# A change to a kernel

A Trainium2 kernel in Tile. Each change is traced through the code before it is run; then its result is given, and at the end why.

## The inputs

From the reference program:

~~~python
kernel_name = 'mk_macaron_d1_jaxref_r8_867f2d'
_drawn_inputs = setup_inputs
def setup_inputs(seed: int=0):
    np.random.seed(seed)
    _w = jnp.asarray
    def _L0_attn_setup():
        import jax, jax.numpy as jnp
        import numpy as np
        B, L, D = (2, 256, 128)
        H, HD = (16, 64)
        LD = 32
        key = jax.random.key(seed)
        ks = jax.random.split(key, 6)
        s = lambda fan_in: 1.0 / np.sqrt(fan_in)
        x_bld = jax.random.normal(ks[0], (B, L, D), dtype=jnp.float32)
        Wq = jax.random.normal(ks[1], (D, H, HD), dtype=jnp.float32) * s(D)
        Wkv_down = jax.random.normal(ks[2], (D, LD), dtype=jnp.float32) * s(D)
        Wk_up = jax.random.normal(ks[3], (LD, H, HD), dtype=jnp.float32) * s(LD)
        Wv_up = jax.random.normal(ks[4], (LD, H, HD), dtype=jnp.float32) * s(LD)
        Wout = jax.random.normal(ks[5], (H, HD, D), dtype=jnp.float32) * s(H * HD)
        return {'x_bld': x_bld, 'Wq': Wq, 'Wkv_down': Wkv_down, 'Wk_up': Wk_up, 'Wv_up': Wv_up, 'Wout': Wout}
    _L0_attn_in = _L0_attn_setup()
    def _L0_ffn_setup():
        import jax, jax.numpy as jnp
        import numpy as np
        INT4_QMAX = 7.0
        def simulate_quantize_int4(w):
            scale = jnp.max(jnp.abs(w)) / INT4_QMAX
            q = jnp.clip(jnp.round(w / scale), -8.0, 7.0)
            return q * scale
        key = jax.random.key(seed)
        k_x, k_w, k_bias, k_a, k_b = jax.random.split(key, 5)
        d_in, features, rank = (128, 128, 16)
        x = jax.random.normal(k_x, (4, 1024, d_in), dtype=jnp.float32)
        kernel = jax.random.normal(k_w, (d_in, features), dtype=jnp.float32)
        bias = jax.random.normal(k_bias, (features,), dtype=jnp.float32)
        a = jax.random.normal(k_a, (d_in, rank), dtype=jnp.float32) * (1.0 / np.sqrt(d_in))
        b = jax.random.normal(k_b, (rank, features), dtype=jnp.float32) * 0.01
        return {'x': x, 'kernel': kernel, 'bias': bias, 'a': a, 'b': b}
    _L0_ffn_in = _L0_ffn_setup()
    _d = {'L0_attn_x_bld': _L0_attn_in['x_bld'], 'L0_attn_Wq': _L0_attn_in['Wq'], 'L0_attn_Wkv_down': _L0_attn_in['Wkv_down'], 'L0_attn_Wk_up': _L0_attn_in['Wk_up'], 'L0_attn_Wv_up': _L0_attn_in['Wv_up'], 'L0_attn_Wout': _L0_attn_in['Wout'], 'L0_ffn_kernel': _L0_ffn_in['kernel'], 'L0_ffn_bias': _L0_ffn_in['bias'], 'L0_ffn_a': _L0_ffn_in['a'], 'L0_ffn_b': _L0_ffn_in['b']}
    _x0 = _d['L0_attn_x_bld']
    _d['L0_attn_x_bld'] = jax.random.normal(jax.random.fold_in(jax.random.key(seed), 1), (16, 512, 128), dtype=_x0.dtype)
    del _x0
    return _d
def setup_inputs(seed=0):
    import zlib
    import numpy as np
    out = dict(_drawn_inputs(seed))
    spreads = {}
    factors = {'L0_ffn_a': 8.0, 'L0_ffn_b': 8.0}
    for name, (base, spread) in spreads.items():
        noise = np.random.default_rng([zlib.crc32(name.encode()), seed]).standard_normal(out[name].shape)
        drawn = base * np.exp(spread * noise) if base else spread * noise
        out[name] = jnp.asarray(drawn.astype(out[name].dtype))
    for name, factor in factors.items():
        out[name] = (out[name] * factor).astype(out[name].dtype)
    return out
~~~

## The kernel

This version passes the check below.

~~~python
from contextlib import ExitStack
import concourse.bass as bass
import concourse.tile as tile
from concourse import bass_isa, mybir
from concourse.bass import ts
from concourse.masks import make_causal_mask, make_identity
from concourse._compat import with_exitstack
F32 = mybir.dt.float32
BF16 = mybir.dt.bfloat16
AF = mybir.ActivationFunctionType
ALU = mybir.AluOpType
AX = mybir.AxisListType
PSUM = bass.MemoryType.PSUM
P = 128
EPS = 1e-5
MASK = -1e30
ROUND = 12582912.0
@with_exitstack
def macaron_kernel(
    ctx: ExitStack,
    tc: tile.TileContext,
    x: bass.AP,
    wq_t: bass.AP,
    wkv: bass.AP,
    wk_t: bass.AP,
    wv_t: bass.AP,
    wout: bass.AP,
    ffn_w: bass.AP,
    ffn_bias: bass.AP,
    ffn_a_t: bass.AP,
    ffn_b: bass.AP,
    out: bass.AP,
):
    nc = tc.nc
    B, L, D = x.shape
    LD = wkv.shape[1]
    R = ffn_b.shape[0]
    HD = 64
    H = wq_t.shape[0] // HD
    NT = L // P
    NW = H * HD // P
    HG = P // LD
    NG = H // HG
    assert D == P and NT * P == L and L <= 512 and HG == 4 and H % HG == 0
    scale = HD**-0.5
    assert scale == 0.125
    const = ctx.enter_context(tc.tile_pool(name="const", bufs=1))
    small = ctx.enter_context(tc.tile_pool(name="small", bufs=6))
    io = ctx.enter_context(tc.tile_pool(name="io", bufs=3))
    act2 = ctx.enter_context(tc.tile_pool(name="act2", bufs=2))
    probs = ctx.enter_context(tc.tile_pool(name="probs", bufs=2))
    dram = ctx.enter_context(tc.tile_pool(name="dram", bufs=4, space=bass.MemoryType.DRAM))
    ps_s = ctx.enter_context(tc.tile_pool(name="ps_s", bufs=2, space=PSUM))
    ps_t = ctx.enter_context(tc.tile_pool(name="ps_t", bufs=1, space=PSUM))
    ps_o = ctx.enter_context(tc.tile_pool(name="ps_o", bufs=1, space=PSUM))
    ps_m = ctx.enter_context(tc.tile_pool(name="ps_m", bufs=1, space=PSUM))
    ctx.enter_context(tc.manual_schedule())
    nc.scalar.preload_act_table_set("natural_log_exp_and_others")
    def load_x(b):
        x_sb = io.tile([P, NT, D], F32, tag="x", name=f"x_{b}")
        nc.sync.dma_start(x_sb, x[b].rearrange("(t p) d -> p t d", p=P))
        return x_sb
    xs = {0: load_x(0)}
    w_sb = const.tile([P, D], F32, tag="w_sb", name="w_sb")
    nc.scalar.dma_start(w_sb, ffn_w)
    a_sb = const.tile([R, D], F32, tag="a_sb", name="a_sb")
    nc.scalar.dma_start(a_sb, ffn_a_t)
    b_sb = const.tile([R, D], F32, tag="b_sb", name="b_sb")
    nc.scalar.dma_start(b_sb, ffn_b)
    bias_sb = const.tile([P, D], F32, tag="bias_sb", name="bias_sb")
    nc.scalar.dma_start(bias_sb, ffn_bias.partition_broadcast(P))
    wkv_sb = const.tile([P, LD], F32, tag="wkv_sb", name="wkv_sb")
    nc.scalar.dma_start(wkv_sb, wkv)
    def load_heads(src, n, name):
        t = const.tile([P, NW, n], F32, tag=name, name=name)
        nc.sync.dma_start(t, src.rearrange("(t p) n -> p t n", p=P))
        return t
    wq_sb = load_heads(wq_t, D, "wq_sb")
    wk_sb = load_heads(wk_t, LD, "wk_sb")
    xs[1] = load_x(1)
    wv_sb = load_heads(wv_t, LD, "wv_sb")
    wo_sb = load_heads(wout, D, "wo_sb")
    ident = const.tile([P, P], F32, tag="ident", name="ident")
    make_identity(nc, ident)
    ones_b = const.tile([P, P], BF16, tag="ones_b", name="ones_b")
    nc.vector.memset(ones_b, 1.0)
    ones_f = const.tile([P, P], F32, tag="ones_f", name="ones_f")
    nc.vector.memset(ones_f, 1.0)
    terms = []
    for k in range(2):
        t3 = const.tile([P, NT, P], BF16, tag=f"terms{k}", name=f"terms{k}")
        nc.vector.memset(t3, 0.0)
        terms.append(t3)
    ident_b = const.tile([P, P], BF16, tag="ident_b", name="ident_b")
    nc.vector.tensor_copy(ident_b, ident)
    eye_b = const.tile([P, LD], BF16, tag="eye_b", name="eye_b")
    for h in range(HG):
        rows = slice(h * LD, (h + 1) * LD)
        nc.vector.tensor_copy(eye_b[rows, :], ident[rows, ts(h, LD)])
    eye2_b = const.tile([P, 2, LD], BF16, tag="eye2_b", name="eye2_b")
    for k in range(2):
        nc.vector.tensor_copy(eye2_b[:, k, :], eye_b)
    mask_w = const.tile([P, NT, P], BF16, tag="mask_w", name="mask_w")
    nc.gpsimd.memset(mask_w, 0.0)
    def masks():
        for h in range(HG):
            rows = slice(h * LD, (h + 1) * LD)
            nc.gpsimd.affine_select(
                mask_w[rows, :, :], mask_w[rows, :, :], pattern=[[-LD, NT], [1, P]],
                compare_op=ALU.is_ge, fill=MASK, base=0, channel_multiplier=-1,
            )
    idle = ps_o.tile([P, 512], F32, tag="o", name="idle")
    def keep_clock(n):
        for _ in range(n):
            nc.tensor.matmul(idle[:, :P], lhsT=ident, rhs=ident, start=True, stop=True)
    def split(v, n, name):
        c = const.tile([P, n], F32, tag=f"{name}_c", name=f"{name}_c")
        hi = const.tile([P, n], F32, tag=f"{name}_hi", name=f"{name}_hi")
        lo = const.tile([P, n], F32, tag=f"{name}_lo", name=f"{name}_lo")
        nc.vector.tensor_scalar(c, v, 4097.0, None, ALU.mult)
        nc.vector.tensor_tensor(hi, c, v, ALU.subtract)
        nc.vector.tensor_tensor(hi, c, hi, ALU.subtract)
        nc.vector.tensor_tensor(lo, v, hi, ALU.subtract)
        return hi, lo
    def divisor(den, name):
        rden = const.tile([P, 1], F32, tag=f"{name}_r", name=f"{name}_r")
        nc.vector.reciprocal(rden, den)
        nden = const.tile([P, 1], F32, tag=f"{name}_n", name=f"{name}_n")
        nc.vector.tensor_scalar(nden, den, -1.0, None, ALU.mult)
        return (rden, *split(nden, 1, f"{name}_sd"))
    def divide(num, den, n, name):
        rden, d_hi, d_lo = den
        q = const.tile([P, n], F32, tag=f"{name}_q", name=f"{name}_q")
        nc.vector.tensor_scalar(q, num, rden, None, ALU.mult)
        q_hi, q_lo = split(q, n, f"{name}_sq")
        rest = const.tile([P, n], F32, tag=f"{name}_e", name=f"{name}_e")
        nc.vector.scalar_tensor_tensor(rest, q_hi, d_hi, num, ALU.mult, ALU.add)
        nc.vector.scalar_tensor_tensor(rest, q_hi, d_lo, rest, ALU.mult, ALU.add)
        nc.vector.scalar_tensor_tensor(rest, q_lo, d_hi, rest, ALU.mult, ALU.add)
        nc.vector.scalar_tensor_tensor(rest, q_lo, d_lo, rest, ALU.mult, ALU.add)
        nc.vector.scalar_tensor_tensor(q, rest, rden, q, ALU.mult, ALU.add)
        return q
    seven = const.tile([P, 1], F32, tag="seven", name="seven")
    nc.vector.memset(seven, 7.0)
    seven = divisor(seven, "qs")
    w_eff = const.tile([P, D], F32, tag="w_eff", name="w_eff")
    def largest_weight():
        wmax = const.tile([P, 1], F32, tag="wmax", name="wmax")
        nc.vector.tensor_reduce(wmax, w_sb, AX.X, ALU.max, apply_absolute_value=True)
        tp = ps_m.tile([P, 512], F32, tag="m", name="wmax_t")
        nc.tensor.transpose(tp[:1, :P], wmax, ident)
        top = const.tile([1, 1], F32, tag="wtop", name="wtop")
        nc.vector.tensor_reduce(top, tp[:1, :P], AX.X, ALU.max)
        row = const.tile([1, P], F32, tag="wrow", name="wrow")
        nc.vector.tensor_scalar(row, ones_f[:1, :], top, None, ALU.mult)
        tp = ps_m.tile([P, 512], F32, tag="m", name="wrow_t")
        nc.tensor.transpose(tp[:, :1], row, ident[:1, :1])
        wmax_all = const.tile([P, 1], F32, tag="wmax_all", name="wmax_all")
        nc.vector.tensor_copy(wmax_all, tp[:, :1])
        return wmax_all
    def quantised(qscale, ab):
        quant = divide(w_sb, divisor(qscale, "qw"), D, "qw")
        nc.vector.tensor_scalar(quant, quant, ROUND, -ROUND, ALU.add, ALU.add)
        nc.vector.tensor_scalar(quant, quant, 7.0, -8.0, ALU.min, ALU.max)
        nc.vector.tensor_scalar(quant, quant, qscale, None, ALU.mult)
        nc.vector.tensor_tensor(w_eff, ab[:, :D], quant, ALU.add)
        nc.vector.tensor_scalar(w_eff, w_eff, 0.5, None, ALU.mult)
    wqk = const.tile([P, NW, 2, LD], F32, tag="wqk", name="wqk")
    wqk_flat = wqk.rearrange("p t r c -> p (t r c)")
    wqk_ps = ps_s.tile([P, 2, 512], F32, tag="sx", name="wqk_ps")
    def query_weights():
        for t in range(NW):
            for r in range(2):
                rows = slice(r * HD, (r + 1) * HD)
                nc.tensor.matmul(
                    wqk_ps[:, r, ts(t, LD)], lhsT=wq_sb[rows, t, :], rhs=wk_sb[rows, t, :],
                    start=True, stop=True,
                )
    def query_weights_out():
        for r in range(2):
            nc.vector.tensor_scalar(
                wqk[:, :, r, :],
                wqk_ps[:, r, : NW * LD].rearrange("p (t c) -> p t c", c=LD),
                scale, None, ALU.mult,
            )
    wvo = const.tile([P, NG, D], F32, tag="wvo", name="wvo")
    def value_weights():
        for r in range(2):
            rows = slice(r * HD, (r + 1) * HD)
            acc = ps_m.tile([P, 512], F32, tag="m", name=f"wvo_ps{r}")
            for g in range(NG):
                for j in range(r, HG, 2):
                    nc.tensor.matmul(
                        acc[ts(j, LD), ts(g, D)], lhsT=wv_sb[rows, (g * HG + j) // 2, :],
                        rhs=wo_sb[rows, (g * HG + j) // 2, :], start=True, stop=True,
                    )
            for j in range(r, HG, 2):
                nc.vector.tensor_copy(
                    wvo[ts(j, LD), :, :], acc[ts(j, LD), : NG * D].rearrange("p (g d) -> p g d", d=D)
                )
            yield
    wkv4 = const.tile([P, HG, LD], F32, tag="wkv4", name="wkv4")
    wkv4_flat = wkv4.rearrange("p j c -> p (j c)")
    def latent_weights():
        for j in range(HG):
            nc.vector.tensor_copy(wkv4[:, j, :], wkv_sb)
    bias_bc = bias_sb.unsqueeze(1).to_broadcast([P, NT, D])
    def ln_stats(src, name, st, blocks):
        if "stats" not in st:
            st["stats"] = small.tile([P, NT, nc.vector.BN_STATS_DIM], F32, tag="stats", name=f"st_{name}")
            st["mv"] = small.tile([P, NT, 2], F32, tag="mv", name=f"mv_{name}")
        for t in blocks:
            nc.vector.bn_stats(st["stats"][:, t, :], src[:, t, :])
        for t in blocks:
            nc.vector.bn_aggr(st["mv"][:, t, :], st["stats"][:, t, :])
        if blocks[-1] == NT - 1:
            st["v"] = small.tile([P, NT], F32, tag="v", name=f"v_{name}")
            nc.vector.tensor_scalar(st["v"], st["mv"][:, :, 1], EPS, 1.0, ALU.add, ALU.mult)
    def ln_rstd(name, st):
        y = st["y"] = small.tile([P, NT], F32, tag="y", name=f"y_{name}")
        nc.scalar.activation(y, st["v"], AF.Ln)
        nc.scalar.activation(y, y, AF.Exp, scale=-0.5)
    def ln_apply(src, name, st):
        v, y = st["v"], st["y"]
        e = small.tile([P, NT], F32, tag="e", name=f"e_{name}")
        nc.vector.tensor_tensor(e, y, y, ALU.mult)
        nc.vector.tensor_tensor(e, e, v, ALU.mult)
        nc.vector.tensor_scalar(e, e, -0.5, 1.5, ALU.mult, ALU.add)
        nc.vector.tensor_tensor(y, y, e, ALU.mult)
        xn = st["xn"] = act2.tile([P, NT, D], F32, tag="xn", name=f"xn_{name}")
        for t in range(NT):
            nc.vector.tensor_scalar(
                xn[:, t, :], src[:, t, :], st["mv"][:, t, 0:1], st["y"][:, t : t + 1],
                ALU.subtract, ALU.mult,
            )
    def ln_turn(name, st, tag):
        tp = ps_m.tile([P, 512], F32, tag="m", name=f"tp_{name}")
        for t in range(NT):
            nc.tensor.transpose(tp[:, ts(t, P)], st["xn"][:, t, :], ident)
        xnt = st["t"] = act2.tile([P, L], F32, tag=tag, name=f"{tag}_{name}")
        nc.scalar.copy(xnt, tp[:, :L])
    def with_bias(src, name, engine):
        xb = act2.tile([P, NT, D], F32, tag="xb", name=f"xb_{name}")
        engine.tensor_tensor(xb, src, bias_bc, ALU.add)
        return xb
    def product(dst, w, mv, start=True, stop=True):
        for h in range(HG):
            nc.tensor.matmul(
                dst[ts(h, LD), :], lhsT=w[:, ts(h, LD)], rhs=mv, start=start, stop=stop, skip_group_check=True
            )
    def ffn(xnt, xb, name, tag, bufs):
        fp = ps_m.tile([P, NT, D], F32, tag="m", name=f"fp_{name}")
        for t in range(NT):
            product(fp[:, t, :], xnt[:, ts(t, P)], w_eff)
        dst = io.tile([P, NT, D], F32, tag=tag, name=f"{tag}_{name}", bufs=bufs)
        nc.vector.tensor_tensor(dst, fp, xb, ALU.add)
        return dst
    def front(b, st):
        x_sb = xs.pop(b)
        if b + 2 < B:
            xs[b + 2] = load_x(b + 2)
        na, nb = f"a{b}", f"b{b}"
        a, c = {}, {}
        ln_stats(x_sb, na, a, (0, 1))
        yield
        ln_stats(x_sb, na, a, (2, 3))
        yield
        if b:
            xb = with_bias(x_sb, na, nc.gpsimd)
            yield
        ln_rstd(na, a)
        yield
        ln_apply(x_sb, na, a)
        yield
        ln_turn(na, a, "xnt")
        yield
        if not b:
            xb = with_bias(x_sb, na, nc.vector)
            yield
        x1 = st["x1"] = ffn(a["t"], xb, na, "x1", 6)
        yield
        ln_stats(x1, nb, c, (0, 1))
        yield
        ln_stats(x1, nb, c, (2, 3))
        yield
        ln_rstd(nb, c)
        yield
        ln_apply(x1, nb, c)
        yield
        ln_turn(nb, c, "xnt_b")
        xnt = c["t"]
        yield
        mp = ps_m.tile([P, 512], F32, tag="m", name=f"kt_ps_{b}")
        product(mp[:, :L], wkv4_flat, xnt)
        kt = st["kt"] = act2.tile([P, L], F32, tag="kt", name=f"kt_{b}", bufs=3)
        nc.vector.tensor_copy(kt, mp[:, :L])
        yield
        qt = st["qt"] = act2.tile([P, NG, L], F32, tag="qt", name=f"qt_{b}", bufs=3)
        def query(g, mp):
            product(mp, wqk_flat[:, ts(g, P)], xnt)
            nc.scalar.copy(qt[:, g, :], mp)
        if b:
            query(0, ps_m.tile([P, L], F32, tag="m", name=f"qt_ps_{b}_0"))
        else:
            query(0, ps_t.tile([P, 2, 512], F32, tag="tx", name=f"qt_ps_{b}_0")[:, 0, :])
        yield
        query(1, ps_m.tile([P, L], F32, tag="m", name=f"qt_ps_{b}_1"))
        yield
        mp = ps_m.tile([P, NT, LD], F32, tag="m", name=f"lat_ps_{b}")
        for t in range(NT):
            product(mp[:, t, :], xnt[:, ts(t, P)], wkv_sb)
        lat = st["lat"] = act2.tile([P, NT, LD], F32, tag="lat", name=f"lat_{b}", bufs=3)
        nc.vector.tensor_copy(lat, mp)
        yield
        for g in range(2, NG):
            query(g, ps_m.tile([P, L], F32, tag="m", name=f"qt_ps_{b}_{g}"))
            yield
    FRONT_STEPS = (-4, -3, -3, -2, 0.5, 1, 4, 5, 6, 6, 7.5, 9, 13, 14, 16, 17, 20, 23)
    FIRST_STEPS = (1, 2, 7, 9)
    SECOND_STEPS = (0, 0, 0, 1, 2.5, 3, 4, 5, 6, 6, 7.5, 8, 13, 14, 16, 17, 20, 23)
    TAIL_STEPS = (5, 6, 7, 9, 10, 11, 12, 13.5, 15, 17, 19)
    LAST_STEPS = (2, 3, 4, 4, 5, 5, 6, 6.5, 8, 8, 9)
    def tail(b, st):
        x2 = io.tile([P, NT, D], F32, tag="x2", name=f"x2_{b}")
        c, nm = {}, f"c{b}"
        for t in range(NT):
            yp = ps_m.tile([P, D], F32, tag="m", name=f"yp_{b}_{t}")
            for g in range(NG):
                product(yp, st["ot"][:, g, ts(t, P)], wvo[:, g, :], g == 0, g == NG - 1)
            nc.vector.tensor_tensor(x2[:, t, :], yp, st["x1"][:, t, :], ALU.add)
            yield
            if t == 2:
                ln_stats(x2, nm, c, (0, 1))
                yield
        ln_stats(x2, nm, c, (2, 3))
        yield
        ln_rstd(nm, c)
        yield
        ln_apply(x2, nm, c)
        yield
        ln_turn(nm, c, "xnt_c")
        yield
        xb = with_bias(x2, nm, nc.gpsimd if b < B - 2 else nc.vector)
        yield
        x3 = ffn(c["t"], xb, nm, "x3", 3)
        nc.sync.dma_start(out[b].rearrange("(t p) d -> p t d", p=P), x3)
        yield
    STEP = [(k, u, p) for u, k in ((0, 0), (0, 1), (0, 2), (1, 0), (1, 1)) for p in (0, 1)]
    T_BLOCKS = (((0, 0, 512, 0),), ((3, 384, 128, 0), (1, 128, 384, P)))
    def s_parts(sc, st, g, kind, u, pair):
        small_, large = [], []
        diag = (sc[:, :, 384:].unsqueeze(2), sc[:, :, 256:].rearrange("p k (d n) -> p k d n", d=2),
                sc.rearrange("p k (u n) -> p k u n", u=2)[:, :, :, P:])[kind]
        for s in range(NT):
            for k in range(2):
                rows = ts(2 * pair + k, LD)
                small_.append((diag[:, k, :, ts(s, LD)], mask_w[rows, s, :],
                               eye2_b[rows, : diag.shape[2], :], s == 0, False))
        for i, v, col in (((3, u, 0),), ((2, u, 0), (0, u, 384)), ((1, 0, 0), (1, 1, 256)))[kind]:
            n = (i + 1) * P
            for k in range(2):
                rows = ts(2 * pair + k, LD)
                large.append((sc[:, k, col : col + n], st["qt"][rows, g + v, ts(i, P)], st["kt"][rows, :n],
                              False, True))
        return small_, large
    def t_parts(sc, st, g, kind, u, pair):
        small_, large = [], []
        for k in range(2):
            h = 2 * pair + k
            rows = ts(h, LD)
            bank = sc[:, k, :]
            if kind < 2:
                for n_, (j, q0, n, col) in enumerate(T_BLOCKS[kind]):
                    small_.append((bank[:, col : col + n], ones_b[h * LD : h * LD + 3, :],
                                   st["rows", g + u][h * LD : h * LD + 3, q0 : q0 + n], n_ == 0, False))
                    large.append((bank[:, col : col + n], st["kt"][rows, ts(j, P)],
                                  st["qt"][rows, g + u, q0 : q0 + n], False, True))
            else:
                both = bank.rearrange("p (b u n) -> p u b n", b=2, u=2)
                for v in range(2):
                    small_.append((both[:, v], ones_b[h * LD : h * LD + 3, :],
                                   st["rows", g + v][h * LD : h * LD + 3, 256:].rearrange("p (b n) -> p b n", b=2),
                                   v == 0, False))
                large.append((both, st["kt"][rows, ts(2, P)],
                              st["qt"][rows, g : g + 2, 256:].rearrange("p u (b n) -> p u b n", b=2), False, True))
        half = len(small_) // 2
        small_ = [x for two in zip(small_[:half], small_[half:]) for x in two]
        half = len(large) // 2
        return small_, [x for two in zip(large[:half], large[half:]) for x in two]
    def probabilities(st, g, kind):
        if ("pt", kind, g) not in st:
            st["pt", kind, g] = probs.tile(
                [P, 2, 4, 2, P], F32, tag=f"pt{kind}", name=f"pt{kind}_{st['b']}_{g}", bufs=1 if kind == 2 else 2
            )
        return st["pt", kind, g]
    def burst(s_at, t_at, r):
        kind, u, pair = STEP[r]
        lists = []
        if t_at:
            st, g = t_at
            pool, tag = (ps_s, "sx") if r % 2 and not s_at else (ps_t, "tx")
            tx = pool.tile([P, 2, 512], F32, tag=tag, name=f"tx_{st['b']}_{g}_{r}")
            lists.append(t_parts(tx, st, g, kind, u, pair))
        if s_at:
            st, g = s_at
            sx = ps_s.tile([P, 2, 512], F32, tag="sx", name=f"sx_{st['b']}_{g}_{r}")
            lists.append(s_parts(sx, st, g, kind, u, 1 - pair))
        for size in range(2):
            seqs = [x[size] for x in lists]
            for i in range(0, max(map(len, seqs), default=0), 2):
                for seq in seqs:
                    for dst, w, mv, first, last in seq[i : i + 2]:
                        nc.tensor.matmul(dst, lhsT=w, rhs=mv, start=first, stop=last, skip_group_check=True)
        if s_at:
            st, g = s_at
            if ("nmax", g) not in st:
                st["nmax", g] = small.tile([P, 2, NT, HG], F32, tag="nmax", name=f"nmax_{st['b']}_{g}")
            nmax = st["nmax", g]
            heads = ts(1 - pair, 2)
            if kind < 2:
                for i, col in (((3, 0),), ((2, 0), (0, 384)))[kind]:
                    nc.vector.tensor_reduce(
                        nmax[:, u, i, heads], sx[:, :, col : col + (i + 1) * P], AX.X, ALU.max, negate=True
                    )
            else:
                nc.vector.tensor_reduce(
                    nmax[:, :, 1, heads], sx.rearrange("p k (u n) -> p u k n", u=2), AX.X, ALU.max, negate=True
                )
        if t_at:
            st, g = t_at
            pt = probabilities(st, g + (u if kind < 2 else 0), kind)[:, pair]
            nc.scalar.activation(
                pt.rearrange("p b k n -> p k b n"), tx.rearrange("p k (b n) -> p k b n", n=P), AF.Exp
            )
            diag = pt[:, : (1 if kind == 0 else 2)].rearrange("p b k n -> p (b k) n")
            nc.gpsimd.affine_select(
                diag, diag, pattern=[[0, diag.shape[1]], [1, P]], compare_op=ALU.is_ge,
                fill=0.0, base=0, channel_multiplier=-1,
            )
    def maxima(st, g, u):
        t3 = terms[u].rearrange("p i (h c) -> p i h c", c=LD)
        left = st["nmax", g][:, u]
        for k in range(3):
            nc.gpsimd.tensor_copy(t3[:, :, :, k], left)
            if k < 2:
                rest = small.tile([P, NT, HG], F32, tag=f"rest{k}", name=f"rest{k}_{st['b']}_{g + u}")
                nc.gpsimd.tensor_tensor(rest, left, t3[:, :, :, k], ALU.subtract)
                left = rest
    def maxima_t(st, g, u):
        tp = ps_m.tile([P, NT, P], F32, tag="m", name=f"mt_{st['b']}_{g + u}")
        for i in range(NT):
            product(tp[:, i, :], terms[u][:, i, :], ident_b)
        rows = st["rows", g + u] = act2.tile([P, L], BF16, tag="rows", name=f"rows_{st['b']}_{g + u}", bufs=4)
        nc.vector.tensor_copy(rows, tp.rearrange("p i q -> p (i q)"))
    def add_01(st, g, pair):
        if pair == 0:
            st["b01", g] = probs.tile([P, 2, 3, 2, P], F32, tag="b01", name=f"b01_{st['b']}_{g}")
        nc.gpsimd.tensor_tensor(
            st["b01", g][:, pair], st["pt", 0, g][:, pair, 1:], st["pt", 1, g][:, pair, 1:], ALU.add
        )
    def add_23(st, g, u):
        both = st["b23", g + u] = probs.tile([P, 2, 2, P], F32, tag="b23", name=f"b23_{st['b']}_{g + u}", bufs=1)
        nc.gpsimd.tensor_tensor(both, st["pt", 2, g][:, :, 2 + u], st["pt", 1, g + u][:, :, 0], ALU.add)
    PIECES = {"0a": ((0, 0, 2, 0, 0),), "0b": ((0, 2, 4, 0, 256),), "1a": ((1, 1, 3, 1, 128),),
              "1b": ((1, 3, 4, 1, 384), (1, 0, 1, 3, 384)), "2": ((2, 0, 4, 2, 256),)}
    def pieces(st, g, u, which):
        for kind, lo, hi, j, q in PIECES[which]:
            if kind < 2:
                tile_ = st["pt", kind, g + u][:, :, lo:hi]
            else:
                tile_ = st["pt", 2, g].rearrange("p r (b u) k n -> p r u b k n", u=2)[:, :, u]
            yield [tile_[:, h // 2, :, h % 2, :] for h in range(HG)], j, q, P * tile_.shape[2]
    def values(st, g, u, *parts):
        if parts[0] == "0a":
            st["o_ps", u] = ps_o.tile([P, 512], F32, tag="o", name=f"o_{st['b']}_{g + u}")
        o_ps = st["o_ps", u]
        for which in parts:
            for heads, j, q, n in pieces(st, g, u, which):
                for h in range(HG):
                    nc.tensor.matmul(
                        o_ps[ts(h, LD), q : q + n].rearrange("p (b n) -> p b n", n=P),
                        lhsT=st["lat"][:, j, :], rhs=heads[h],
                        start=which == "0a", stop=True, skip_group_check=True,
                    )
        if parts[-1] == "2":
            st["osb", g + u] = act2.tile([P, L], F32, tag="osb", name=f"osb_{st['b']}_{g + u}", bufs=4)
            nc.scalar.copy(st["osb", g + u], o_ps)
    def sums(st, g, u):
        b, g1 = st["b"], g + u
        s_ps = ps_o.tile([P, 512], F32, tag="o", name=f"s_{b}_{g1}")
        tiles = ((st["pt", 0, g1][:, :, :1], 0), (st["b01", g1], P), (st["pt", 2, g][:, :, u : u + 1], 256),
                 (st["b23", g1].unsqueeze(2), 384))
        for n_, (tile_, q) in enumerate(tiles):
            for h in range(HG):
                nc.tensor.matmul(
                    s_ps[ts(h, LD), q : q + P * tile_.shape[2]].rearrange("p (b n) -> p b n", n=P),
                    lhsT=ones_f[:, :LD], rhs=tile_[:, h // 2, :, h % 2, :],
                    start=n_ == 0, stop=True, skip_group_check=True,
                )
        ssb = act2.tile([P, L], F32, tag="ssb", name=f"ssb_{b}_{g1}", bufs=3)
        nc.scalar.copy(ssb, s_ps)
        sums_d = dram.tile([HG, L], F32, tag="sums", name=f"sums_{b}_{g1}")
        for h in range(HG):
            nc.sync.dma_start(sums_d[h : h + 1], ssb[h * LD : h * LD + 1, :])
        st["sums", g1] = small.tile([P, HG * L // P], F32, tag="sum", name=f"sum_{b}_{g1}")
        nc.sync.dma_start(st["sums", g1], sums_d.rearrange("h n -> (h n)").rearrange("(p n) -> p n", p=P))
    def direct(st, g):
        return st["b"] == B - 1 and g >= NG - 2
    def outputs(st, g, u, half, bank):
        g1 = g + u
        p0, p1, p2 = st["pt", 0, g1], st["pt", 1, g1], st["pt", 2, g].rearrange("p r (b u) k n -> p r u b k n", u=2)[:, :, u]
        if half == 0:
            parts = [(p0[:, :, :2], 0, 0), (p1[:, :, 1:2], 1, P)]
        else:
            parts = [(p0[:, :, 2:], 0, 0), (p1[:, :, 2:], 1, 0), (p2, 2, 0), (p1[:, :, :1], 3, P)]
        for col, first in ((0, True), (256, False)):
            for n_, (tile_, j, q) in enumerate(parts):
                for h in range(HG):
                    nc.tensor.matmul(
                        bank[ts(h, LD), col + q : col + q + P * tile_.shape[2]].rearrange("p (b n) -> p b n", n=P),
                        lhsT=ones_f[:, :LD] if col else st["lat"][:, j, :], rhs=tile_[:, h // 2, :, h % 2, :],
                        start=first and n_ == 0, stop=True, skip_group_check=True,
                    )
        rec = act2.tile([P, 256], F32, tag="late", name=f"late_{g1}_{half}")
        nc.vector.reciprocal(rec, bank[:, 256:])
        nc.vector.tensor_tensor(turned(st)[:, g1, ts(half, 256)], bank[:, :256], rec, ALU.mult)
    def turned(st):
        if "ot" not in st:
            st["ot"] = act2.tile([P, NG, L], F32, tag="ot", name=f"ot_{st['b']}")
        return st["ot"]
    def reciprocals(st, g):
        rec = small.tile([P, HG * L // P], F32, tag="rec", name=f"rec_{st['b']}_{g}")
        nc.vector.reciprocal(rec, st["sums", g])
        recs = dram.tile([HG, L], F32, tag="recs", name=f"recs_{st['b']}_{g}")
        nc.sync.dma_start(recs.rearrange("h n -> (h n)").rearrange("(p n) -> p n", p=P), rec)
        rb = st["rb", g] = act2.tile([P, L], F32, tag="rb", name=f"rb_{st['b']}_{g}", bufs=3)
        for h in range(HG):
            nc.sync.dma_start(rb[ts(h, LD), :], recs[h : h + 1, :].partition_broadcast(LD))
    def normalise(st, g):
        nc.gpsimd.tensor_tensor(turned(st)[:, g, :], st["osb", g], st["rb", g], ALU.mult)
    def last_tail(st):
        b = st["b"]
        yp = ps_s.tile([P, 2, 512], F32, tag="sx", name=f"yp_{b}")[:, 0, :].rearrange("p (t d) -> p t d", d=D)
        def project(g):
            for t in range(NT):
                nc.tensor.matmul(
                    yp[:, t, :], lhsT=st["ot"][:, g, ts(t, P)], rhs=wvo[:, g, :],
                    start=(g == 0 and t == 0), stop=(g == NG - 1), skip_group_check=True,
                )
        for g in range(NG - 1):
            project(g)
            yield
        project(NG - 1)
        x2 = io.tile([P, NT, D], F32, tag="x2", name=f"x2_{b}")
        stats = small.tile([P, NT, nc.vector.BN_STATS_DIM], F32, tag="stats", name=f"st_c{b}")
        mv = small.tile([P, NT, 2], F32, tag="mv", name=f"mv_c{b}")
        nc.vector.tensor_tensor(x2, yp, st["x1"], ALU.add)
        for t in range(NT):
            nc.vector.bn_stats(stats[:, t, :], x2[:, t, :])
        for t in range(NT):
            nc.vector.bn_aggr(mv[:, t, :], stats[:, t, :])
        v, y, e = (small.tile([P, NT], F32, tag=k, name=f"{k}_c{b}") for k in "vye")
        nc.vector.tensor_scalar(v, mv[:, :, 1], EPS, 1.0, ALU.add, ALU.mult)
        nc.scalar.activation(y, v, AF.Ln)
        nc.scalar.activation(y, y, AF.Exp, scale=-0.5)
        nc.vector.tensor_tensor(e, y, y, ALU.mult)
        nc.vector.tensor_tensor(e, e, v, ALU.mult)
        nc.vector.tensor_scalar(e, e, -0.5, 1.5, ALU.mult, ALU.add)
        nc.vector.tensor_tensor(y, y, e, ALU.mult)
        xn = act2.tile([P, NT, D], F32, tag="xn", name=f"xn_c{b}")
        xnt = act2.tile([P, NT, P], F32, tag="xnt_c", name=f"xnt_c_c{b}")
        tps = ps_s.tile([P, 2, 512], F32, tag="sx", name=f"tp_c{b}")
        fp = ps_o.tile([P, NT, D], F32, tag="o", name=f"fp_c{b}")
        x3 = io.tile([P, NT, D], F32, tag="x3", name=f"x3_c{b}")
        for t in range(NT):
            nc.vector.tensor_scalar(xn[:, t, :], x2[:, t, :], mv[:, t, 0:1], y[:, t : t + 1], ALU.subtract, ALU.mult)
        nc.vector.tensor_tensor(x2, x2, bias_bc, ALU.add)
        for t in range(NT):
            nc.tensor.transpose(tps[:, t // 2, ts(t % 2, P)], xn[:, t, :], ident)
        for u in range(2):
            nc.scalar.copy(xnt[:, ts(u, 2), :], tps[:, u, : 2 * P].rearrange("p (t n) -> p t n", n=P))
        for t in range(NT):
            nc.tensor.matmul(fp[:, t, :], lhsT=xnt[:, t, :], rhs=w_eff, start=True, stop=True)
        for u in range(2):
            nc.vector.tensor_tensor(x3[:, ts(u, 2), :], fp[:, ts(u, 2), :], x2[:, ts(u, 2), :], ALU.add)
            queue = nc.scalar if u else nc.sync
            queue.dma_start(out[b].rearrange("(t p) d -> p t d", p=P)[:, ts(u, 2), :], x3[:, ts(u, 2), :])
        yield
    states = [{"b": b} for b in range(B)]
    groups = [(states[b], g) for b in range(B) for g in range(0, NG, 2)]
    N = len(groups)
    STEPS = len(STEP)
    first = front(0, states[0])
    masks()
    keep_clock(6)
    next(first)
    next(first)
    next(first)
    wmax_all = largest_weight()
    qscale = divide(wmax_all, seven, 1, "qs")
    query_weights()
    nc.vector.tensor_scalar(bias_sb, bias_sb, 0.5, None, ALU.mult)
    next(first)
    next(first)
    ab = ps_m.tile([P, 512], F32, tag="m", name="ab")
    nc.tensor.matmul(ab[:, :D], lhsT=a_sb, rhs=b_sb, start=True, stop=True)
    quantised(qscale, ab)
    keep_clock(14)
    next(first)
    next(first)
    next(first)
    next(first)
    next(first)
    query_weights_out()
    latent_weights()
    keep_clock(16)
    next(first)
    next(first)
    next(first)
    next(first)
    def at(n):
        return groups[n] if 0 <= n < N else None
    WINDOW = NG // 2 * STEPS
    LAST = (N + 1) * STEPS
    todo = {}
    def plan(gen, base, steps):
        for x in steps:
            todo.setdefault(base + x, []).append(gen)
    plan(first, 0, FIRST_STEPS)
    for b in range(1, B):
        plan(front(b, states[b]), (b - 1) * WINDOW, SECOND_STEPS if b == 1 else FRONT_STEPS)
    for b in range(B - 1):
        plan(tail(b, states[b]), (b + 2) * WINDOW, LAST_STEPS if b == B - 2 else TAIL_STEPS)
    plan(value_weights(), 0, (25, 26))
    plan(last_tail(states[B - 1]), LAST, (0, 0, 1, 1))
    VALUES = {3: (0, "0a"), 4: (0, "0b"), 5: (0, "1a"), 6: (0, "1b"), 7: (0, "2"), 9: (1, "0a"),
              0: (1, "0b"), 1: (1, "1a", "1b", "2")}
    for step in range(LAST + 2):
        slot, r = divmod(step, STEPS)
        s_at, t_at, p_at, n_at = (at(slot - k) for k in range(4))
        def parts(when):
            gens = todo.pop(when, ())
            for gen in gens:
                next(gen, None)
            return bool(gens)
        parts(step - 0.5)
        if s_at and r == 6:
            maxima(*s_at, 0)
        if t_at and r == 0:
            maxima(*t_at, 1)
        if s_at or t_at:
            burst(s_at, t_at, r)
        if t_at and not direct(*t_at):
            st, g = t_at
            kind, u, pair = STEP[r]
            if kind == 1:
                add_01(st, g + u, pair)
            if r == 5:
                add_23(st, g, 0)
            if r == 9:
                add_23(st, g, 1)
        for at_, when_r, when_n, u in ((p_at, 1, None, 0), (p_at, None, 4, 0), (p_at, 6, 9 if slot == N else None, 1), (n_at, None, 1, 1)):
            if at_ and not direct(*at_) and not (at_ is n_at and slot > N):
                st, g = at_
                if r == when_r:
                    reciprocals(st, g + u)
                if r == when_n:
                    normalise(st, g + u)
        if s_at and r == 8:
            maxima_t(*s_at, 0)
        if t_at and r == 2:
            maxima_t(*t_at, 1)
        some = r in (3, 9) and parts(step)
        if r in VALUES:
            u, *which = VALUES[r]
            at_ = t_at if r > 2 else p_at
            if at_ and not direct(*at_):
                values(*at_, u, *which)
        for at_, when, u in ((t_at, 8, 0), (p_at, 2, 1)):
            if at_ and r == when and not direct(*at_):
                sums(*at_, u)
        if t_at and direct(*t_at) and r in (5, 7):
            outputs(*t_at, 0, r // 7, ps_o.tile([P, 512], F32, tag="o", name=f"o_last_{r}"))
        if p_at and direct(*p_at):
            bank = ps_t.tile([P, 2, 512], F32, tag="tx", name="o_last_t")[:, 0, :] if r else ps_o.tile([P, 512], F32, tag="o", name="o_last_o")
            outputs(*p_at, 1, r, bank)
        if not parts(step) and not some and not t_at:
            keep_clock(1)
    assert not todo
def kernel(
    L0_attn_x_bld, L0_attn_Wq, L0_attn_Wkv_down, L0_attn_Wk_up, L0_attn_Wv_up, L0_attn_Wout,
    L0_ffn_kernel, L0_ffn_bias, L0_ffn_a, L0_ffn_b,
):
    import numpy as np
    import concourse.bacc as bacc
    from concourse.bass_utils import run_bass_kernel_spmd
    def heads_first(w):
        w = np.asarray(w)
        return w.reshape(w.shape[0], -1).T
    wout = np.asarray(L0_attn_Wout)
    bias = np.asarray(L0_ffn_bias)
    ins = {
        "x": L0_attn_x_bld,
        "wq_t": heads_first(L0_attn_Wq),
        "wkv": L0_attn_Wkv_down,
        "wk_t": heads_first(L0_attn_Wk_up),
        "wv_t": heads_first(L0_attn_Wv_up),
        "wout": wout.reshape(-1, wout.shape[2]),
        "ffn_w": L0_ffn_kernel,
        "ffn_bias": bias.reshape(1, -1),
        "ffn_a_t": np.asarray(L0_ffn_a).T,
        "ffn_b": L0_ffn_b,
    }
    nc = bacc.Bacc("TRN2", target_bir_lowering=False, num_devices=1)
    arrays, args = {}, []
    for name, a in ins.items():
        a = np.ascontiguousarray(a)
        arrays[f"in_{name}_dram"] = a
        args.append(
            nc.dram_tensor(f"in_{name}_dram", a.shape, mybir.dt.from_np(a.dtype), kind="ExternalInput").ap()
        )
    shape = arrays["in_x_dram"].shape
    args.append(nc.dram_tensor("out_0_dram", shape, F32, kind="ExternalOutput").ap())
    with tile.TileContext(nc) as tc:
        macaron_kernel(tc, *args)
    r = run_bass_kernel_spmd(nc, [arrays], core_ids=[0])
    return r.results[0]["out_0_dram"]
~~~

## The check

Each version is built for the chip and then run in the instruction-level simulator with its race detector on. The run must end, and the outputs must be finite and agree with the reference within bounds. A version can fail by a data race, a semaphore race, a deadlock, NaN or inf, wrong values, a read of memory that it has not written, or a refusal by the build. The simulator fills memory that was never written with NaN and refuses most reads of bytes that still belong to an earlier tile. Tile gives a tile its slot at its first write; tiles of one tag take their slots in the order in which the code first writes them, while other ready work may be reordered; a deadlock over slots is found when the kernel is built.

## Change 1, to the kernel above

~~~diff
--- before.py
+++ after.py
@@ -91,6 +91,10 @@
         t3 = const.tile([P, NT, P], BF16, tag=f"terms{k}", name=f"terms{k}")
         nc.vector.memset(t3, 0.0)
         terms.append(t3)
+    eps = const.tile([P, 1], F32, tag="eps", name="eps")
+    nc.vector.memset(eps, EPS)
+    centre = const.tile([P, P], F32, tag="centre", name="centre")
+    nc.vector.tensor_scalar(centre, ident, -1.0 / D, None, ALU.add)
     ident_b = const.tile([P, P], BF16, tag="ident_b", name="ident_b")
     nc.vector.tensor_copy(ident_b, ident)
     eye_b = const.tile([P, LD], BF16, tag="eye_b", name="eye_b")
@@ -144,9 +148,11 @@
     nc.vector.memset(seven, 7.0)
     seven = divisor(seven, "qs")
     w_eff = const.tile([P, D], F32, tag="w_eff", name="w_eff")
-    def largest_weight():
+    def largest_of_rows():
         wmax = const.tile([P, 1], F32, tag="wmax", name="wmax")
         nc.vector.tensor_reduce(wmax, w_sb, AX.X, ALU.max, apply_absolute_value=True)
+        return wmax
+    def largest_weight(wmax):
         tp = ps_m.tile([P, 512], F32, tag="m", name="wmax_t")
         nc.tensor.transpose(tp[:1, :P], wmax, ident)
         top = const.tile([1, 1], F32, tag="wtop", name="wtop")
@@ -165,6 +171,11 @@
         nc.vector.tensor_scalar(quant, quant, qscale, None, ALU.mult)
         nc.vector.tensor_tensor(w_eff, ab[:, :D], quant, ALU.add)
         nc.vector.tensor_scalar(w_eff, w_eff, 0.5, None, ALU.mult)
+    w_mid = const.tile([P, D], F32, tag="w_mid", name="w_mid")
+    def centred():
+        mid = ps_m.tile([P, 512], F32, tag="m", name="w_mid_ps")
+        nc.tensor.matmul(mid[:, :D], lhsT=centre, rhs=w_eff, start=True, stop=True)
+        nc.vector.tensor_copy(w_mid, mid[:, :D])
     wqk = const.tile([P, NW, 2, LD], F32, tag="wqk", name="wqk")
     wqk_flat = wqk.rearrange("p t r c -> p (t r c)")
     wqk_ps = ps_s.tile([P, 2, 512], F32, tag="sx", name="wqk_ps")
@@ -213,32 +224,35 @@
             nc.vector.bn_stats(st["stats"][:, t, :], src[:, t, :])
         for t in blocks:
             nc.vector.bn_aggr(st["mv"][:, t, :], st["stats"][:, t, :])
-        if blocks[-1] == NT - 1:
-            st["v"] = small.tile([P, NT], F32, tag="v", name=f"v_{name}")
-            nc.vector.tensor_scalar(st["v"], st["mv"][:, :, 1], EPS, 1.0, ALU.add, ALU.mult)
     def ln_rstd(name, st):
         y = st["y"] = small.tile([P, NT], F32, tag="y", name=f"y_{name}")
-        nc.scalar.activation(y, st["v"], AF.Ln)
+        nc.scalar.activation(y, st["mv"][:, :, 1], AF.Ln, bias=eps)
         nc.scalar.activation(y, y, AF.Exp, scale=-0.5)
+    def ln_newton(name, st):
+        var, y = st["mv"][:, :, 1], st["y"]
+        e = small.tile([P, NT], F32, tag="e", name=f"e_{name}")
+        r = st["r"] = small.tile([P, NT], F32, tag="r", name=f"r_{name}")
+        cols = [slice(t, t + 1) for t in range(NT)]
+        for t in cols:
+            nc.vector.tensor_scalar(e[:, t], var[:, t], EPS, y[:, t], ALU.add, ALU.mult)
+        for t in cols:
+            nc.vector.tensor_scalar(e[:, t], e[:, t], y[:, t], -0.5, ALU.mult, ALU.mult)
+        for t in cols:
+            nc.vector.tensor_scalar(r[:, t], e[:, t], 1.5, y[:, t], ALU.add, ALU.mult)
     def ln_apply(src, name, st):
-        v, y = st["v"], st["y"]
-        e = small.tile([P, NT], F32, tag="e", name=f"e_{name}")
-        nc.vector.tensor_tensor(e, y, y, ALU.mult)
-        nc.vector.tensor_tensor(e, e, v, ALU.mult)
-        nc.vector.tensor_scalar(e, e, -0.5, 1.5, ALU.mult, ALU.add)
-        nc.vector.tensor_tensor(y, y, e, ALU.mult)
-        xn = st["xn"] = act2.tile([P, NT, D], F32, tag="xn", name=f"xn_{name}")
+        xn = act2.tile([P, NT, D], F32, tag="xn", name=f"xn_{name}")
         for t in range(NT):
             nc.vector.tensor_scalar(
-                xn[:, t, :], src[:, t, :], st["mv"][:, t, 0:1], st["y"][:, t : t + 1],
-                ALU.subtract, ALU.mult,
+                xn[:, t, :], src[:, t, :], st["mv"][:, t, 0:1], st["r"][:, t : t + 1], ALU.subtract, ALU.mult
             )
-    def ln_turn(name, st, tag):
+        return xn
+    def turn(src, name, tag, copy):
         tp = ps_m.tile([P, 512], F32, tag="m", name=f"tp_{name}")
         for t in range(NT):
-            nc.tensor.transpose(tp[:, ts(t, P)], st["xn"][:, t, :], ident)
-        xnt = st["t"] = act2.tile([P, L], F32, tag=tag, name=f"{tag}_{name}")
-        nc.scalar.copy(xnt, tp[:, :L])
+            nc.tensor.transpose(tp[:, ts(t, P)], src[:, t, :], ident)
+        xt = act2.tile([P, L], F32, tag=tag, name=f"{tag}_{name}")
+        copy(xt, tp[:, :L])
+        return xt
     def with_bias(src, name, engine):
         xb = act2.tile([P, NT, D], F32, tag="xb", name=f"xb_{name}")
         engine.tensor_tensor(xb, src, bias_bc, ALU.add)
@@ -248,13 +262,17 @@
             nc.tensor.matmul(
                 dst[ts(h, LD), :], lhsT=w[:, ts(h, LD)], rhs=mv, start=start, stop=stop, skip_group_check=True
             )
-    def ffn(xnt, xb, name, tag, bufs):
+    def ffn(xt, st, xb, name, tag, bufs):
         fp = ps_m.tile([P, NT, D], F32, tag="m", name=f"fp_{name}")
         for t in range(NT):
-            product(fp[:, t, :], xnt[:, ts(t, P)], w_eff)
+            product(fp[:, t, :], xt[:, ts(t, P)], w_mid)
         dst = io.tile([P, NT, D], F32, tag=tag, name=f"{tag}_{name}", bufs=bufs)
-        nc.vector.tensor_tensor(dst, fp, xb, ALU.add)
+        for t in range(NT):
+            nc.vector.scalar_tensor_tensor(
+                dst[:, t, :], fp[:, t, :], st["r"][:, t : t + 1], xb[:, t, :], ALU.mult, ALU.add
+            )
         return dst
+    spare = {}
     def front(b, st):
         x_sb = xs.pop(b)
         if b + 2 < B:
@@ -265,19 +283,14 @@
         yield
         ln_stats(x_sb, na, a, (2, 3))
         yield
-        if b:
-            xb = with_bias(x_sb, na, nc.gpsimd)
-            yield
         ln_rstd(na, a)
         yield
-        ln_apply(x_sb, na, a)
-        yield
-        ln_turn(na, a, "xnt")
-        yield
-        if not b:
-            xb = with_bias(x_sb, na, nc.vector)
-            yield
-        x1 = st["x1"] = ffn(a["t"], xb, na, "x1", 6)
+        xt = turn(x_sb, na, "xt_a", nc.vector.tensor_copy if b else nc.scalar.copy)
+        yield
+        ln_newton(na, a)
+        xb = with_bias(x_sb, na, nc.gpsimd if b else nc.vector)
+        yield
+        x1 = st["x1"] = ffn(xt, a, xb, na, "x1", 6)
         yield
         ln_stats(x1, nb, c, (0, 1))
         yield
@@ -285,10 +298,10 @@
         yield
         ln_rstd(nb, c)
         yield
-        ln_apply(x1, nb, c)
-        yield
-        ln_turn(nb, c, "xnt_b")
-        xnt = c["t"]
+        ln_newton(nb, c)
+        xn = ln_apply(x1, nb, c)
+        yield
+        xnt = turn(xn, nb, "xnt_b", nc.scalar.copy)
         yield
         mp = ps_m.tile([P, 512], F32, tag="m", name=f"kt_ps_{b}")
         product(mp[:, :L], wkv4_flat, xnt)
@@ -306,25 +319,29 @@
         yield
         query(1, ps_m.tile([P, L], F32, tag="m", name=f"qt_ps_{b}_1"))
         yield
-        mp = ps_m.tile([P, NT, LD], F32, tag="m", name=f"lat_ps_{b}")
-        for t in range(NT):
-            product(mp[:, t, :], xnt[:, ts(t, P)], wkv_sb)
-        lat = st["lat"] = act2.tile([P, NT, LD], F32, tag="lat", name=f"lat_{b}", bufs=3)
-        nc.vector.tensor_copy(lat, mp)
-        yield
         for g in range(2, NG):
             query(g, ps_m.tile([P, L], F32, tag="m", name=f"qt_ps_{b}_{g}"))
             yield
-    FRONT_STEPS = (-4, -3, -3, -2, 0.5, 1, 4, 5, 6, 6, 7.5, 9, 13, 14, 16, 17, 20, 23)
-    FIRST_STEPS = (1, 2, 7, 9)
-    SECOND_STEPS = (0, 0, 0, 1, 2.5, 3, 4, 5, 6, 6, 7.5, 8, 13, 14, 16, 17, 20, 23)
-    TAIL_STEPS = (5, 6, 7, 9, 10, 11, 12, 13.5, 15, 17, 19)
-    LAST_STEPS = (2, 3, 4, 4, 5, 5, 6, 6.5, 8, 8, 9)
+        bank = spare["bank"] = ps_m.tile([P, 4, NT, LD], F32, tag="m", name=f"lat_ps_{b}")
+        mp = bank[:, 1]
+        for t in range(NT):
+            product(mp[:, t, :], xnt[:, ts(t, P)], wkv_sb)
+        lat = st["lat"] = act2.tile([P, NT, LD], F32, tag="lat", name=f"lat_{b}", bufs=3)
+        spare["copy"] = lambda: nc.vector.tensor_copy(lat, mp)
+        yield
+    FRONT_STEPS = (-5, -5, -4, -3, -2, 4, 5, 6, 6, 7.5, 9, 13, 14, 16, 20, 23, 25)
+    FIRST_STEPS = (1, 5, 7, 9)
+    SECOND_STEPS = (0, 1, 2, 2, 3, 4, 5, 6, 6, 7.5, 8, 13, 14, 16, 20, 23, 25)
+    TAIL_STEPS = (5, 6, 7, 9, 10, 11, 12, 15, 17, 19)
+    LAST_STEPS = (2, 3, 4, 4, 5, 5, 6, 7, 8, 9)
     def tail(b, st):
         x2 = io.tile([P, NT, D], F32, tag="x2", name=f"x2_{b}")
         c, nm = {}, f"c{b}"
         for t in range(NT):
-            yp = ps_m.tile([P, D], F32, tag="m", name=f"yp_{b}_{t}")
+            if "bank" in spare:
+                yp = spare.pop("bank")[:, 0].rearrange("p t c -> p (t c)")
+            else:
+                yp = ps_m.tile([P, D], F32, tag="m", name=f"yp_{b}_{t}")
             for g in range(NG):
                 product(yp, st["ot"][:, g, ts(t, P)], wvo[:, g, :], g == 0, g == NG - 1)
             nc.vector.tensor_tensor(x2[:, t, :], yp, st["x1"][:, t, :], ALU.add)
@@ -336,13 +353,12 @@
         yield
         ln_rstd(nm, c)
         yield
-        ln_apply(x2, nm, c)
-        yield
-        ln_turn(nm, c, "xnt_c")
-        yield
+        xt = turn(x2, nm, "xt_c", nc.scalar.copy)
+        yield
+        ln_newton(nm, c)
         xb = with_bias(x2, nm, nc.gpsimd if b < B - 2 else nc.vector)
         yield
-        x3 = ffn(c["t"], xb, nm, "x3", 3)
+        x3 = ffn(xt, c, xb, nm, "x3", 3)
         nc.sync.dma_start(out[b].rearrange("(t p) d -> p t d", p=P), x3)
         yield
     STEP = [(k, u, p) for u, k in ((0, 0), (0, 1), (0, 2), (1, 0), (1, 1)) for p in (0, 1)]
@@ -559,30 +575,26 @@
             nc.vector.bn_stats(stats[:, t, :], x2[:, t, :])
         for t in range(NT):
             nc.vector.bn_aggr(mv[:, t, :], stats[:, t, :])
-        v, y, e = (small.tile([P, NT], F32, tag=k, name=f"{k}_c{b}") for k in "vye")
-        nc.vector.tensor_scalar(v, mv[:, :, 1], EPS, 1.0, ALU.add, ALU.mult)
-        nc.scalar.activation(y, v, AF.Ln)
-        nc.scalar.activation(y, y, AF.Exp, scale=-0.5)
-        nc.vector.tensor_tensor(e, y, y, ALU.mult)
-        nc.vector.tensor_tensor(e, e, v, ALU.mult)
-        nc.vector.tensor_scalar(e, e, -0.5, 1.5, ALU.mult, ALU.add)
-        nc.vector.tensor_tensor(y, y, e, ALU.mult)
-        xn = act2.tile([P, NT, D], F32, tag="xn", name=f"xn_c{b}")
-        xnt = act2.tile([P, NT, P], F32, tag="xnt_c", name=f"xnt_c_c{b}")
+        st_c = {"mv": mv}
+        ln_rstd(f"c{b}", st_c)
+        ln_newton(f"c{b}", st_c)
+        xnt = act2.tile([P, NT, P], F32, tag="xt_c", name=f"xt_c_c{b}")
         tps = ps_s.tile([P, 2, 512], F32, tag="sx", name=f"tp_c{b}")
         fp = ps_o.tile([P, NT, D], F32, tag="o", name=f"fp_c{b}")
         x3 = io.tile([P, NT, D], F32, tag="x3", name=f"x3_c{b}")
         for t in range(NT):
-            nc.vector.tensor_scalar(xn[:, t, :], x2[:, t, :], mv[:, t, 0:1], y[:, t : t + 1], ALU.subtract, ALU.mult)
-        nc.vector.tensor_tensor(x2, x2, bias_bc, ALU.add)
-        for t in range(NT):
-            nc.tensor.transpose(tps[:, t // 2, ts(t % 2, P)], xn[:, t, :], ident)
+            nc.tensor.transpose(tps[:, t // 2, ts(t % 2, P)], x2[:, t, :], ident)
+        xb = act2.tile([P, NT, D], F32, tag="xb", name=f"xb_c{b}")
+        nc.vector.tensor_tensor(xb, x2, bias_bc, ALU.add)
         for u in range(2):
             nc.scalar.copy(xnt[:, ts(u, 2), :], tps[:, u, : 2 * P].rearrange("p (t n) -> p t n", n=P))
         for t in range(NT):
-            nc.tensor.matmul(fp[:, t, :], lhsT=xnt[:, t, :], rhs=w_eff, start=True, stop=True)
+            nc.tensor.matmul(fp[:, t, :], lhsT=xnt[:, t, :], rhs=w_mid, start=True, stop=True)
         for u in range(2):
-            nc.vector.tensor_tensor(x3[:, ts(u, 2), :], fp[:, ts(u, 2), :], x2[:, ts(u, 2), :], ALU.add)
+            for t in (2 * u, 2 * u + 1):
+                nc.vector.scalar_tensor_tensor(
+                    x3[:, t, :], fp[:, t, :], st_c["r"][:, t : t + 1], xb[:, t, :], ALU.mult, ALU.add
+                )
             queue = nc.scalar if u else nc.sync
             queue.dma_start(out[b].rearrange("(t p) d -> p t d", p=P)[:, ts(u, 2), :], x3[:, ts(u, 2), :])
         yield
@@ -592,20 +604,21 @@
     STEPS = len(STEP)
     first = front(0, states[0])
     masks()
+    wmax = largest_of_rows()
+    next(first)
+    next(first)
+    next(first)
     keep_clock(6)
-    next(first)
-    next(first)
-    next(first)
-    wmax_all = largest_weight()
+    wmax_all = largest_weight(wmax)
     qscale = divide(wmax_all, seven, 1, "qs")
+    next(first)
     query_weights()
     nc.vector.tensor_scalar(bias_sb, bias_sb, 0.5, None, ALU.mult)
-    next(first)
-    next(first)
     ab = ps_m.tile([P, 512], F32, tag="m", name="ab")
     nc.tensor.matmul(ab[:, :D], lhsT=a_sb, rhs=b_sb, start=True, stop=True)
     quantised(qscale, ab)
-    keep_clock(14)
+    keep_clock(8)
+    centred()
     next(first)
     next(first)
     next(first)
@@ -613,7 +626,7 @@
     next(first)
     query_weights_out()
     latent_weights()
-    keep_clock(16)
+    keep_clock(20)
     next(first)
     next(first)
     next(first)
@@ -631,7 +644,7 @@
         plan(front(b, states[b]), (b - 1) * WINDOW, SECOND_STEPS if b == 1 else FRONT_STEPS)
     for b in range(B - 1):
         plan(tail(b, states[b]), (b + 2) * WINDOW, LAST_STEPS if b == B - 2 else TAIL_STEPS)
-    plan(value_weights(), 0, (25, 26))
+    plan(value_weights(), 0, (26, 27))
     plan(last_tail(states[B - 1]), LAST, (0, 0, 1, 1))
     VALUES = {3: (0, "0a"), 4: (0, "0b"), 5: (0, "1a"), 6: (0, "1b"), 7: (0, "2"), 9: (1, "0a"),
               0: (1, "0b"), 1: (1, "1a", "1b", "2")}
@@ -686,6 +699,9 @@
             outputs(*p_at, 1, r, bank)
         if not parts(step) and not some and not t_at:
             keep_clock(1)
+        spare.pop("bank", None)
+        if "copy" in spare:
+            spare.pop("copy")()
     assert not todo
 def kernel(
     L0_attn_x_bld, L0_attn_Wq, L0_attn_Wkv_down, L0_attn_Wk_up, L0_attn_Wv_up, L0_attn_Wout,
~~~

### Trace

**Step 1, the hunks.**
- Constants: `eps` [P,1], `centre` [P,P] and later `w_mid` [P,D] join pool const.
- `largest_of_rows` is split from `largest_weight`, and `centred()` takes one ps_m tile.
- LayerNorm: tag "v" is dropped and "r" added. `ln_rstd` takes `bias=eps`, and `ln_newton` works column by column.
- `turn` replaces `ln_turn`. Tags "xnt" and "xnt_c" become "xt_a" and "xt_c".
- `ffn` uses `w_mid`, then multiplies by r and adds xb.
- `front`: steps are reordered, and lat moves last into a shared ps_m bank with a deferred copy held in `spare`.
- `tail`: the first yp may use that bank. Step tables change.
- `last_tail`: same algebra, a separate xb, and tag "xt_c".
- Preamble order and `keep_clock` counts change, value_weights moves to 26, 27, and the loop end drains `spare`.

**Step 2, algebra.** Is `r * (x @ w_mid)` equal to the normalised product? `centre` is `ident + (-1/D)`, symmetric, so `lhsT=centre, rhs=w_eff` gives (I − 11ᵀ/D)W. Multiplying a row x by it gives (x − mean)W, and r scales each token row. In `ffn` the token is the output partition, so the `st["r"][:, t : t + 1]` pointer is per token. Newton: e = (var+EPS)·y, then e·y·(−0.5), then r = (e+1.5)·y. This is y(1.5 − 0.5·v·y²), as before. The Ln input is var + eps through the bias. The values agree up to fp32 rounding.

**Step 3, operand rules.** `scalar_tensor_tensor` reads fp (PSUM), r (SBUF) and xb (SBUF), so it has one PSUM tensor, which the Trainium skill's PSUM page allows. `tensor_scalar` mixes an immediate with a [P,1] pointer; the page on scalar operands describes an immediate beside another scalar. The ACTIVATE bias is a [P,1] operand, a form the ScalarE page gives. GpSimd `with_bias` touches only SBUF.

**Step 4, generator counts.** `front` yields: stats, stats, rstd, turn, newton+xb, ffn, stats, stats, rstd, apply, turn, kt, q0, q1, q2, q3, lat = 17. FRONT_STEPS has 17 entries and SECOND_STEPS 17. For b=0: 3+1+5+4 = 13 calls beforehand, plus 4 in FIRST_STEPS. `tail` yields: three yp, stats, the fourth yp, stats, rstd, turn, newton+xb, ffn = 10. TAIL_STEPS and LAST_STEPS have 10 each. All keys are reached, so `assert not todo` holds.

**Step 5, preamble order.** Is `w_mid` written before its first reader? `quantised` writes w_eff, `centred()` follows, then calls 5 to 9 run and call 6 is ffn. The bias halving comes before call 5, which reads `bias_bc`. `ab` is read inside `quantised` before `centred` takes ps_m's only slot. Call 4 (turn) takes ps_m after `largest_weight` has read wrow_t.

**Step 6, production before use.** Batch 0: q1 at step 1, first read at step 4 (kind 2 uses g+1). q2 at 5 and q3 at 7 are read from 10 and 14. lat at 9 is read by `values` at 13. Batch b≥1 has base 20(b−1): kt at 13, q0 at 14, q1 at 16, all before 20b. q2 is at 20b, read at 20b+10; q3 at 20b+3, read from 20b+14; lat at 20b+5, read at 20b+13. Even b=15 gives lat at 305 and its first read at 313.

**Step 7, the deferred copy.** ps_m has one slot. Can another "m" tile be written between the lat products and `spare.pop("copy")()`? That would be a cycle where Vector, in its fixed order, reads the new tile ahead of the lat copy: PE waits for a release that needs a later Vector copy. Lat runs in `parts(20b+5)`, r=5, the last work of that step. Gens there, in plan order: front b (lat), front b+1 with x=5 (piece 7, `ln_stats`, no PSUM), and tail b−2 with x=5, its first yp. The tail finds `"bank" in spare` and takes `bank[:, 0]`, so no new tile appears. Step 45: lat_2, stats of front 3, tail 0 t=0. Step 305: lat_15 and tail 13. Step 25: lat_1 with no tail, and value_weights waits until 26. Step 9: `some` runs lat early, but t_at is None, `maxima_t` belongs to r=8, and nothing takes ps_m before the copy. The last tail (14) starts at 322 with no bank present. The cycle does not arise.

**Step 8, accumulation bits in the shared bank.** [P,4,4,32] fp32 is 2048 bytes, one bank. Lat occupies columns 128–255, yp 0–127. Lat products are issued first, each complete in one matmul. yp's g=0 start clears the quadrant's bits but not data, as the Trainium skill's PSUM page says, and g=1..3 add only to yp. No lat group is open during yp. Vector reads yp, then lat; both follow PE through the tile's dependencies. The lambda's `lat` and `mp` are not rebound before the call.

**Step 9, slot rotation.** xb has two slots: the front writes it at 18 (mod 20) and reads it at 4; the tail writes at 17 and reads at 19. At each allocation the tile two back is already consumed. xt_a lives from −3 to 4, xt_c 15 to 19, xnt_b 9 to 25 with the next at 29: two slots suffice. Tag "r" has six slots and three uses per window. x_{b+2} replaces x_{b−1}, last read 17 steps earlier. xb in `last_tail` comes at 331, after tail 14's ffn at 329.

**Step 10, SBUF bytes.** The sum is near the limit, so with 32-byte padding, before the change: const 26016, io 15×2048 = 30720, act2 20480+75264 = 95744, probs 40960+12288+2048 = 55296, small 608×6 = 3648 (six bn_stats values assumed). Total 211424. Added: 32+512+512 = 1056; "v" to "r" and the renamed tags add nothing. New total 212480, against 208 KiB = 212992. It fits by 512 bytes. Any fixed constants the builder reserves are not printed; a few small ones still fit.

**Step 11, idle tile and last tail.** `keep_clock` writes `idle` only in the preamble and when t_at is None with no parts. That is slot 0 only, since steps 330 and 331 have parts, so `idle` never follows another ps_o tile. In `last_tail`, x2 is no longer changed in place; transposes and xb both only read it, and `st_c["r"]` is written before x3.

**Step 12, weighing.** No wrong value, cycle or stale read was found. The riskiest access is the delayed read of `mp` from a bank shared with yp. It is closed by `yp = spare.pop("bank")[:, 0]` together with the drain at step end. What doubt remains is the 512-byte SBUF margin. The forecast is a pass.

Verdict before the run: it passes the check (chance of passing: 86 in 100).

### Result

The version passed the check. It also gave the right result on a Trainium2 chip.

## Why change 1 passed

A near version deadlocked:

~~~text
DeadlockException: Deadlock detected!
Tile wvo_ps0_1413 (needed by I-1414, InstMatmult from kernel.py::204) is waiting for a slot of tag 'm' of pool 'ps_m' (bufs=1); all of that tag's slots are held by lat_ps_1_1389.
If the tiles on a line above must be live at the same time, raise bufs= for their tag or give some of them another tag.
  line 740, in kernel: with tile.TileContext(nc) as tc:
~~~

From that version to this one:

~~~diff
--- before.py
+++ after.py
@@ -645,5 +645,5 @@
     for b in range(B - 1):
         plan(tail(b, states[b]), (b + 2) * WINDOW, LAST_STEPS if b == B - 2 else TAIL_STEPS)
-    plan(value_weights(), 0, (25, 26))
+    plan(value_weights(), 0, (26, 27))
     plan(last_tail(states[B - 1]), LAST, (0, 0, 1, 1))
     VALUES = {3: (0, "0a"), 4: (0, "0b"), 5: (0, "1a"), 6: (0, "1b"), 7: (0, "2"), 9: (1, "0a"),
~~~

The easiest place to break is the lat bank. `front` writes `lat_ps_{b}` into the only `ps_m` slot, but its copy waits in `spare["copy"]` until the step ends. No other "m" tile that Vector reads ahead of that copy may be first written in between.

For batch 1, `SECOND_STEPS` ends in 25 with base 0, so `lat_ps_1` is written at step 25. `plan(value_weights(), 0, (26, 27))` starts the value weights one step later, after `spare.pop("copy")()`.

The near version had `(25, 26)`. The fronts are planned first, so step 25 ran the lat products and then `value_weights`. Its first matmul needed a slot while `lat_ps_1` was held, and the only read of the lat values was still unissued behind it. The message says this: `wvo_ps0_1413` waits for tag 'm' (bufs=1), held by `lat_ps_1_1389`. The message gives the slot rule, and the printed code gives the order.

In later windows a tail's first yp meets lat at 20b+5, as tail 0 does at step 45. There `yp = spare.pop("bank")[:, 0]` reuses the held bank instead of asking for a slot. The yp start flag clears bits, not data (the Trainium skill's PSUM page), and every lat matmul is already complete.

The trace in hindsight. The forecast was right, and step 7 decided it: it asks whether an "m" tile can come between the lat products and the copy, and records "value_weights waits until 26". The near version's deadlock confirms that this was the real risk.

Step 9 is false in "last read 17 steps earlier". That holds from b=3. For b=2, x_1 is last read at step 3 and x_4 is loaded at step 15, which is 12 steps; x_0 is last read in the preamble. The order is still safe.

Step 10 assumed six bn_stats values and could not see any builder-reserved constants. Its total recounts to 212480 bytes, and the passing build settles that the kernel fits, though not the exact margin. The chip run gave the right result too.

To carry over. When the read that frees a one-slot PSUM tile is deferred to the end of a scheduling step, list every generator planned on that same step, in plan order, and check that none first writes another tile of that tag before the deferred read.
